# A change to a kernel

A Trainium2 kernel in raw Bass. Each change is traced through the code before it is run; then its result is given, and at the end why.

## The inputs

The reference program's inputs, by name, type and shape:

~~~text
x: float32 [8, 512, 512]
ctx_2048: float32 [8, 512, 1024]
itok_Bx1_68_817: int32 [8, 1]
mask_BxS2_ik0: int32 [8, 512]
g_xattn: float32 [2]
g_ffn: float32 [2]
L0_xattn_b: float32 [512]
L0_ffn_weight: float32 [512, 512]
L0_ffn_aux_weight1: float32 [512, 512]
L0_ffn_aux_weight2: float32 [512, 512]
L0_ffn_bias: float32 [512]
L1_xattn_b: float32 [1]
L1_ffn_w_gate: float32 [1536, 512]
L1_ffn_w_up: float32 [1536, 512]
L1_ffn_w_down: float32 [512, 1536]
~~~

## The kernel

This version passes the check below. Parts that the changes do not touch are left out, as marked.

~~~python
from contextlib import ExitStack
import concourse.bass as bass
import numpy as np
from concourse import mybir
F32 = mybir.dt.float32
F32R = mybir.dt.float32r
BF16 = mybir.dt.bfloat16
F16 = mybir.dt.float16
I32 = mybir.dt.int32
I16 = mybir.dt.int16
U16 = mybir.dt.uint16
ALU = mybir.AluOpType
ACT = mybir.ActivationFunctionType
AX = mybir.AxisListType
RMAX = bass.bass_isa.ReduceOp.max
P = 128
B, S, D = 8, 512, 512
T = S // P
C = D // P
# ... lines 20 to 35 stand in the diff
class Held:
    def __init__(self, sem):
        self.act, self.dve, self.pool, self.sp = (sem("held_" + e) for e in ("act", "dve", "pool", "sp"))
def bank_of(what):
    if what[0].endswith("_turn") and what[0] != "f_turn":
        return "ad"[what[2] % 2]
    if what[0] == "f_turn":
        return "a"
    return "d" if what[0] == "f_mm" and what[2] == 1 else None
def holds(what):
# ... lines 46 to 81 stand in the diff
        assert len(used) == len(set(used)), jobs
# ... lines 83 to 101 stand in the diff
        self.bi = None if pair is None else 2 * pair + par
        self.next_par = 0 if pair is None else 1 - par
        self.next_b = 0 if pair is None else (2 * pair + 1 if par == 0 else (2 * pair + 2) % B)
    def count(self, numbers, what, each=1, more=0):
        pre, per = numbers
        if self.bi is None:
            return OFF + each * pre[what] + more
        return self.bi * (each * len(per)) + each * (len(pre) + per[what]) + more + OFF
    def unit(self, u):
# ... lines 111 to 116 stand in the diff
    w_in = [sb(f"w_in{k}", [P, C, D], F32) for k in range(4)]
    w_leftT = sb("w_leftT", [P, C, P], F32)
    loaded = sem("w_loaded")
    turned = sem("w_turned")
    done = sem("w_done")
    moved = sem("w_moved")
    def pe_program(pe):
        pe.wait_ge(loaded, 16 * 4)
        for n in range(2 * C):
# ... lines 126 to 151 left out
def phase1(nc, sb, sem, held, dram, gates, banks, ident, w_ffn):
    iota = sb("iota", [P, S], F32)
    half = sb("half", [P, 1], F32)
    b0_row = sb("b0_row", [P, S], F32)
    b1_col = sb("b1_col", [P, 1], F32)
    ffn_bias = sb("ffn_bias", [P, D], F32)
    seq_i = sb("seq_i", [P, B], I32)
    seq_f = sb("seq_f", [P, B], F32)
    nbias = sb("nbias", [P, 2, 2, S], F32)
    x = sb("x", [P, 2, T, D], F32)
    kv = sb("kv", [P, 2, 2 * D], F32)
    kT = sb("kT", [P, 2, H0, S], F32R)
    v = sb("v", [P, 2, T, 3, D], BF16)
    v_rest = sb("v_rest", [P, D], F32)
    qT = [sb("q0T", [P, 2, H0, P], F32R), sb("q1T", [P, 2, H0, P], F32R)]
    parts = {j: sb("parts_" + j, [P, H0, 3, DH0], F32R) for j in ("q", "k")}
# ... lines 168 to 179 stand in the diff
    o_sb = [sb("o_sb0", [P, D], F32), sb("o_sb1", [P, D], F32)]
    ymax = sb("ymax", [P, T], F32)
    yall = dram["yall"]
    s_bank, pT_bank, o_bank, misc = banks[0:2], banks[2:4], banks[4:6], {"a": banks[6], "d": banks[7]}
    consts_in = sem("consts_in")
    gates_ready = sem("gates_ready")
    seq_ready = sem("seq_ready")
    x_in = [sem("x_in0"), sem("x_in1")]
    kv_in = [sem("kv_in0"), sem("kv_in1")]
    mask_in = sem("mask_in")
    x_store, y_store = sem("x_store"), sem("y_store")
# ... lines 191 to 193 left out
    exp_done = sem("exp_done")
    pT_ready = sem("pT_ready")
    hi_done = sem("hi_done")
    lo_done = sem("lo_done")
    pv_done = sem("pv_done")
    filled = {"a": sem("a_filled"), "d": sem("d_filled")}
    freed = {"a": sem("a_freed"), "d": sem("d_freed")}
    stats = {j: sem("stats_" + j) for j in NORMS}
    rs_step = {j: sem("rs_step_" + j) for j in NORMS}
    normed = {j: sem("normed_" + j) for j in NORMS}
    hi_part = {j: sem("hi_part_" + j) for j in parts}
    lo_part = {j: sem("lo_part_" + j) for j in parts}
    v_step = sem("v_step")
    end_step = [sem("end_step0"), sem("end_step1")]
    x_step = [sem("x_step0"), sem("x_step1")]
    f_tanh = sem("f_tanh")
    f_step = sem("f_step")
    y_max = sem("y_max")
# ... lines 212 to 214 left out
    def x_tile(place, j, t):
        if j == "q":
            layer, t = t
            par, t = (place.par, t) if layer else tile_of_q0(place, t)
        else:
            par = place.par
        return x[:, par, t, :]
    def emptied(what, place):
        if what[0] == "f_turn":
            return xnT[:, :, :].rearrange("p c i -> p (c i)"), misc["a"][:, :]
        kind, a, g = what
        bank = misc[bank_of(what)][0:ST, :].rearrange("p (k i) -> p k i", k=4)
        if kind == "k_turn":
            return kT[0:ST, place.next_par, 4 * g:4 * g + 4, P * a:P * a + P], bank
        layer, t = a
        t = t if layer else tile_of_q0(place, t)[1]
        return qT[layer][0:ST, t % 2, 4 * g:4 * g + 4, :], bank
    def wait_turned(eng, place, j, what):
        jobs = PROLOGUE if place.bi is None else JOBS
        turns = [w for w in jobs if w[0] == j + "_turn"]
        before = [w for w in turns if jobs.index(w) < jobs.index(what)]
        if not before and place.bi is None:
            return
        for k in "ad":
            w = [w for w in (before or turns) if bank_of(w) == k][-1]
            n = place.count(BANK_NO[k], w, 1, 1)
            eng.wait_ge(filled[k], n if before else n - len(BANK_NO[k][1]))
    def pe_job(pe, place, what):
        kind, k = what[0], bank_of(what)
        if kind in ("q_turn", "k_turn"):
            j, g = kind[0], what[2]
            if g == 0:
                no, w = (KV_NO, ("kv_split", what[1])) if j == "k" else (NORM_NO[j], ("norm", j, what[1]))
                pe.wait_ge(hi_part[j], place.count(no, w, 1, 1))
                pe.wait_ge(lo_part[j], place.count(no, w, 1, 1))
            pe.wait_ge(freed[k], place.count(BANK_NO[k], what))
            for n in range(4):
                h = 4 * g + n
                src = parts[j][:, h, :, :].bitcast(F32).rearrange("p a d -> p (a d)")
                last = nc.tensor.transpose(misc[k][0:ST, P * n:P * n + P], src, ident[:, :])
            last.then_inc(filled[k], 1)
        elif kind == "f_turn":
            pe.wait_ge(normed["f"], place.count(NORM_NO["f"], ("norm", "f", what[1]), 1, 1))
            pe.wait_ge(freed["a"], place.count(BANK_NO["a"], what))
            for c in range(C):
                last = nc.tensor.transpose(misc["a"][:, P * c:P * c + P], xn["f"][:, P * c:P * c + P], ident[:, :])
            last.then_inc(filled["a"], 1)
        elif kind == "f_mm":
            if what[2] == 0:
                pe.wait_ge(freed["a"], place.count(BANK_NO["a"], ("f_turn", what[1]), 1, 1))
                pe.wait_ge(freed["d"], place.count(BANK_NO["d"], ("f_mm", what[1], 1)))
            for c in range(2 * what[2], 2 * what[2] + 2):
                last = nc.tensor.matmul(misc["d"][:, :], xnT[:, c, :], w_ffn[:, c, :], start=(c == 0), stop=(c == C - 1))
            if what[2] == 1:
                last.then_inc(filled["d"], 1)
    def pe_scores(pe, place, u):
        _, layer, t, h = UNITS[u]
        if h == 0:
            job = t if layer else t - 1
            for k, g in (("a", G - 2), ("d", G - 1)):
                if job >= 0:
                    pe.wait_ge(freed[k], place.count(BANK_NO[k], ("q_turn", (layer, job), g), 1, 1))
                else:
                    pe.wait_ge(freed[k], place.bi * len(BANK_NO[k][1]) + (len(BANK_NO[k][0]) + OFF))
            if u == 0:
                pe.wait_ge(v_step, place.bi * (4 * T) + (4 * T + OFF))
        pe.wait_ge(exp_done, place.unit(u - 2))
        stacks = [2 * h, 2 * h + 1] if layer else [h]
        for n, k in enumerate(stacks):
            last = nc.tensor.matmul(s_bank[u % 2][:, :], qT[layer][0:ST, t % 2, k, :],
                                    kT[0:ST, place.par, k, :], start=(n == 0), stop=(n == len(stacks) - 1))
        last.then_inc(s_ready, 1)
    def pe_turn(pe, place, u):
        pe.wait_ge(exp_done, place.unit(u))
        pe.wait_ge(lo_done, place.unit(u - 2))
        for c in range(T):
            last = nc.tensor.transpose(pT_bank[u % 2][:, P * c:P * c + P], p[:, u % 2, P * c:P * c + P], ident[:, :])
        last.then_inc(pT_ready, 1)
    def pe_values(pe, place, u):
        k, layer, t, h = UNITS[u]
        dh = DH1 if layer else DH0
        if h == 0:
            was = SEGMENTS[k - 2]
            pe.wait_ge(end_step[was[0]], place.nth(3 * T, 3 * was[1] + 3 - (3 * T if k < 2 else 0)))
# ... lines 299 to 305 stand in the diff
    def pe_program(pe):
        for s in (s_ready, pT_ready, pv_done, *filled.values()):
            pe.sem_inc(s, OFF)
# ... lines 309 to 333 stand in the diff
            wait_turned(act, place, "k", what)
            split_high("k", kv[:, kc % 2, 0:D])
        elif bank_of(what) == "a":
            act.wait_ge(filled["a"], place.count(BANK_NO["a"], what, 1, 1))
            if kind == "f_turn":
                act.wait_ge(filled["d"], place.count(BANK_NO["d"], ("f_mm", what[1], 1)))
            out, bank = emptied(what, place)
            nc.scalar.activation(out, bank, ACT.Copy).then_inc(freed["a"], 1)
        elif kind == "f_out":
            act.wait_ge(freed["d"], place.count(BANK_NO["d"], ("f_mm", what[1], 1), 1, 1))
            nc.scalar.activation(f_out[:, :], f_out[:, :], ACT.Tanh).then_inc(f_tanh, 1)
    def high_and_low(j):
        if j == "k":
            return parts[j][:, :, 0:2, :], parts[j][:, :, 2, :]
        return parts[j][:, :, 0:3:2, :], parts[j][:, :, 1, :]
    def split_high(j, src):
        src = src.rearrange("p (h d) -> p h d", h=H0).unsqueeze(2).broadcast_to([P, H0, 2, DH0])
        nc.scalar.activation(high_and_low(j)[0], src, ACT.Copy).then_inc(hi_part[j], 1)
    def kv_loaded(place, kc):
        n = kc // 2 + 1
        return 16 * n if place.bi is None else place.bi * 32 + 16 * (2 + n)
    def act_exp(act, place, u):
        _, layer, t, h = UNITS[u]
        act.wait_ge(max_ready, place.unit(u))
        act.wait_ge(pT_ready, place.unit(u - 2))
        if h == 0:
            act.wait_ge(end_step[layer], place.nth(3 * T, 3 * t - 3))
        nc.scalar.activation(p[:, u % 2, :], s_bank[u % 2][:, :], ACT.Exp, bias=nmax[:, u % 4:u % 4 + 1], scale=-1.0,
# ... lines 362 to 386 stand in the diff
        dve.wait_ge(exp_done, place.unit(u - 4))
        dve.sem_inc(held.dve, 1)
        out = s_bank[u % 2][:, :]
        nc.vector.tensor_tensor_reduce(out, out, nbias[:, place.par, layer, :], 1.0, BIG, ALU.add, ALU.min,
# ... lines 391 to 398 stand in the diff
        if kind == "norm":
            j, t = what[1:]
            if j == "q" and t == (0, T - 1):
                par = place.next_par
                if place.bi is None:
                    dve.wait_ge(x_in[0], 16)
                else:
                    dve.wait_ge(x_in[par], place.pair * 16 + (16 if par else 32))
            elif j == "f":
                dve.wait_ge(x_step[0], place.nth(T, t + 1))
            elif j == "q" and t[0] == 1:
                dve.wait_ge(f_step, place.nth(2 * T, 2 * t[1] + 2))
            elif j == "y":
# ... lines 412 to 418 stand in the diff
            dve.wait_ge(filled["d"], place.count(BANK_NO["d"], what, 1, 1))
            out, bank = emptied(what, place)
            nc.vector.tensor_copy(out, bank).then_inc(freed["d"], 1)
        elif kind in ("end0", "end1"):
            layer, t = int(kind[3]), what[1]
            dh, heads = (DH1, H1) if layer else (DH0, H0)
            k, u = SEGMENTS.index((layer, t)), END[layer, t] - 1
            dve.wait_ge(exp_done, place.unit(u))
            nc.vector.reciprocal(rinv[layer][:, :], rsum[layer][:, t % 2, :]).then_inc(end_step[layer], 1)
            dve.wait_ge(end_step[layer], place.nth(3 * T, 3 * t + 1))
            nc.vector.tensor_scalar(rinv[layer][:, :], rinv[layer][:, :], gates[:, layer:layer + 1], None,
                                    ALU.mult).then_inc(end_step[layer], 1)
            dve.wait_ge(end_step[layer], place.nth(3 * T, 3 * t + 2))
            dve.wait_ge(pv_done, place.unit(u))
            dve.wait_ge(x_step[layer], place.nth(T, t))
            nc.vector.tensor_tensor(o_sb[layer][:, :].rearrange("p (h d) -> p h d", h=heads),
                                    o_bank[k % 2][:, :].rearrange("p (h d) -> p h d", h=heads),
                                    rinv[layer][:, :].unsqueeze(2).broadcast_to([P, heads, dh]),
                                    ALU.mult).then_inc(end_step[layer], 1)
        elif kind == "f_mm" and what[2] == 1:
            dve.wait_ge(filled["d"], place.count(BANK_NO["d"], what, 1, 1))
            dve.wait_ge(f_step, place.nth(2 * T, 2 * what[1]))
            nc.vector.tensor_tensor(f_out[:, :], misc["d"][:, :], ffn_bias[:, :], ALU.add).then_inc(freed["d"], 1)
        elif kind == "y_out":
            t = what[1]
            dve.wait_ge(normed["y"], place.count(NORM_NO["y"], ("norm", "y", t), 1, 1))
            nc.vector.tensor_reduce(yall[:, bass.ds(place.bi * T + t, 1)], xn["y"][:, :], AX.X, ALU.max,
                                    apply_absolute_value=True).then_inc(y_max, 1)
        elif kind == "bias":
            par = place.next_par
            col = seq_f[:, 0:1] if place.bi is None else seq_f[:, bass.ds(place.next_b, 1)]
            dve.wait_ge(mask_in, 16 if place.bi is None else place.bi * 16 + 32)
            nc.vector.tensor_scalar(nbias[:, par, 0, :], iota[:, :], col, MASK0, ALU.is_ge, ALU.mult).then_inc(bias_step, 1)
            nc.vector.tensor_scalar(nbias[:, par, 1, :], mask_row(par), -MASK1, MASK1, ALU.mult, ALU.add).then_inc(bias_step, 1)
            dve.wait_ge(bias_step, place.count(BIAS_NO, what, 4, 2))
            nc.vector.tensor_tensor(nbias[:, par, 0, :], nbias[:, par, 0, :], b0_row[:, :], ALU.subtract).then_inc(bias_step, 1)
            nc.vector.tensor_scalar(nbias[:, par, 1, :], nbias[:, par, 1, :], b1_col[:, 0:1], None,
                                    ALU.subtract).then_inc(bias_step, 1)
            dve.wait_ge(bias_step, place.count(BIAS_NO, what, 4, 4))
    def dve_program(dve):
        for s in (max_ready, lo_done, freed["d"], *stats.values(), y_max, bias_step):
            dve.sem_inc(s, OFF)
        for s in end_step:
            dve.sem_inc(s, OFF)
        dve.wait_ge(consts_in, N_CONSTS)
        nc.vector.tensor_copy(seq_f[:, :], seq_i[:, :]).then_inc(seq_ready, 1)
        nc.vector.memset(half[:, :], -0.5).then_inc(seq_ready, 1)
        dve.wait_ge(seq_ready, 2)
# ... lines 467 to 482 stand in the diff
        nc.gpsimd.tensor_tensor(low, src.rearrange("p (h d) -> p h d", h=H0), high[:, :, 0, :].bitcast(F32),
# ... lines 484 to 516 stand in the diff
            split_low(pool, place, "k", KV_NO, what, kv[:, kc % 2, 0:D])
            vals, out = kv[:, kc % 2, D:2 * D], v[:, place.next_par, kc]
            if place.bi is not None:
                pool.wait_ge(pv_done, place.unit(-1))
            pool.sem_inc(held.pool, 1)
            nc.gpsimd.tensor_scalar(out[:, 0, :], vals, 1.0, 1.0, ALU.mult, ALU.mult).then_inc(v_step, 1)
            pool.wait_ge(v_step, place.count(KV_NO, what, 4, 1))
            nc.gpsimd.tensor_tensor(v_rest[:, :], vals, out[:, 0, :], ALU.subtract).then_inc(v_step, 1)
            pool.wait_ge(v_step, place.count(KV_NO, what, 4, 2))
            pool.sem_inc(held.pool, 1)
            nc.gpsimd.tensor_scalar(out[:, 1, :], v_rest[:, :], 1.0, 1.0, ALU.mult, ALU.mult).then_inc(v_step, 1)
            pool.wait_ge(v_step, place.count(KV_NO, what, 4, 3))
            nc.gpsimd.tensor_tensor(out[:, 2, :], v_rest[:, :], out[:, 1, :], ALU.subtract).then_inc(v_step, 1)
            pool.wait_ge(v_step, place.count(KV_NO, what, 4, 4))
        elif kind in ("end0", "end1"):
            layer, t = int(kind[3]), what[1]
            xt = x[:, place.par, t, :]
            pool.wait_ge(end_step[layer], place.nth(3 * T, 3 * t + 3))
            nc.gpsimd.tensor_tensor(xt, xt, o_sb[layer][:, :], ALU.add).then_inc(x_step[layer], 1)
        elif kind == "f_out":
            t = what[1]
            xt = x[:, place.par, t, :]
            pool.wait_ge(f_tanh, place.nth(T, t + 1))
            pool.sem_inc(held.pool, 1)
            nc.gpsimd.tensor_scalar(f_out[:, :], f_out[:, :], gates[:, 2:3], 1.0, ALU.mult, ALU.mult).then_inc(f_step, 1)
# ... lines 542 to 559 stand in the diff
        return ap.partition_broadcast(P)
    def sp_program(sp):
        sp.sem_inc(x_store, 16)
        sp.sem_inc(y_store, 16)
        sp.dma_start(iota[:, :], dram["iota"].partition_broadcast(P)).then_inc(consts_in, 16)
        sp.dma_start(b0_row[:, :], dram["L0_xattn_b"].partition_broadcast(P)).then_inc(consts_in, 16)
        sp.dma_start(b1_col[:, :], dram["L1_xattn_b"].partition_broadcast(P)).then_inc(consts_in, 16)
        sp.dma_start(ffn_bias[:, :], dram["L0_ffn_bias"].partition_broadcast(P)).then_inc(consts_in, 16)
        sp.dma_start(seq_i[:, :], dram["itok_Bx1_68_817"].rearrange("b o -> (b o)").partition_broadcast(P)).then_inc(consts_in, 16)
# ... lines 569 to 572 left out
        for kc in range(T):
            load_kv(sp, Place(), kc)
        with sp.Fori(0, B // 2) as pair:
            for par in (0, 1):
                place = Place(pair, par)
                sp.wait_ge(x_store, place.bi * (16 * T) + 16)
                sp.wait_ge(x_step[1], place.nth(T, 0))
                sp.dma_start(x[:, 1 - par, :, :], rows(dram["x"], place.next_b)).then_inc(x_in[1 - par], 16)
                sp.wait_ge(max_ready, place.unit(-1))
                sp.dma_start(mask_row(1 - par), dram["mask_BxS2_ik0"][place.next_b].partition_broadcast(P)).then_inc(mask_in, 16)
                for what in JOBS:
                    if what[0] == "kv_split":
                        load_kv(sp, place, what[1])
                    elif what[0] == "y_out":
                        t = what[1]
                        sp.wait_ge(x_step[1], place.nth(T, t + 1))
                        sp.dma_start(dram["x_mid"][place.bi * T + t], x[:, par, t, :]).then_inc(x_store, 16)
                        sp.wait_ge(normed["y"], place.count(NORM_NO["y"], ("norm", "y", t), 1, 1))
                        sp.dma_start(dram["y_mid"][place.bi * T + t], xn["y"][:, :]).then_inc(y_store, 16)
        sp.wait_ge(x_store, 16 * (B * T + 1))
        sp.wait_ge(y_store, 16 * (B * T + 1))
    def load_kv(sp, place, kc):
        if place.bi is not None or kc >= 2:
            what = ("kv_split", kc)
            sp.wait_ge(hi_part["k"], place.count(KV_NO, what, 1, -1))
            sp.sem_inc(held.sp, 1)
            sp.wait_ge(v_step, place.count(KV_NO, what, 4, -4))
        sp.dma_start(kv[:, kc % 2, :], dram["ctx_2048"][place.next_b, P * kc:P * kc + P, :]).then_inc(kv_in[kc % 2], 16)
    return pe_program, act_program, dve_program, pool_program, sp_program
I = 1536
N_BLK = B * S // 512
# ... lines 604 to 614 left out
class Turns:
    def __init__(self, nc, sb, sem, held, name, banks, ident):
# ... lines 617 to 620 left out
        self.scale = sb(name + "_scale", [P, 2, D // WBLK], F32)
# ... lines 622 to 632 left out
    def quantise_x(self, dve, n, half_n, k, x_inv):
        dve.wait_ge(self.loaded[k], 16 * half_n + 16)
        self.nc.vector.tensor_scalar(self.raw[:, k, :], self.raw[:, k, :], x_inv[:, 0:1], ROUND,
                                     ALU.mult, ALU.add).then_inc(self.quantised, 1)
    def quantise_w(self, dve, n, half_n, n4, k):
        size, scale, inv = self.size[:, k, :], self.scale[:, k, :], self.inv[:, k, :]
# ... lines 639 to 643 left out
        self.nc.vector.tensor_scalar(scale, size, 1.0 / WMAX, TINY, ALU.mult, ALU.max).then_inc(self.w_step, 1)
        dve.wait_ge(self.w_step, n4 + 2 + OFF)
        self.nc.vector.reciprocal(inv, scale).then_inc(self.w_step, 1)
        dve.wait_ge(self.w_step, n4 + 3 + OFF)
        blocks = self.raw[:, k, :].rearrange("p (b w) -> p b w", w=WBLK)
        self.nc.vector.tensor_tensor(blocks, blocks, inv.unsqueeze(2).broadcast_to([P, D // WBLK, WBLK]),
                                     ALU.mult).then_inc(self.w_step, 1)
# ... lines 651 to 653 left out
    def restore_x(self, pool, n, k):
# ... lines 655 to 657 left out
        self.nc.gpsimd.tensor_scalar(self.src[:, k, :], self.raw[:, k, :], -ROUND, 1.0, ALU.add,
                                     ALU.mult).then_inc(self.restored, 1)
    def restore_w(self, pool, n, k):
        pool.wait_ge(self.quantised, n + 1 + OFF)
        pool.wait_ge(self.turned, n - 1 + OFF)
        self.nc.gpsimd.tensor_tensor(self.src[:, k, :].rearrange("p (b w) -> p b w", w=WBLK),
                                     self.raw[:, k, :].rearrange("p (b w) -> p b w", w=WBLK),
                                     self.scale[:, k, :].unsqueeze(2).broadcast_to([P, D // WBLK, WBLK]),
                                     ALU.mult).then_inc(self.restored, 1)
# ... lines 667 to 673 left out
    def put_high(self, act, n, k, out):
        act.wait_ge(self.turned, n + 1 + OFF)
        act.sem_inc(self.held.act, 1)
        self.nc.scalar.activation(out, self.banks[k][:, :].rearrange("p (c i) -> p c i", i=P),
                                  ACT.Copy).then_inc(self.high, 1)
    def put_low(self, dve, n, k, out, high):
        dve.wait_ge(self.high, n + 1 + OFF)
        self.nc.vector.tensor_tensor(out, self.banks[k][:, :].rearrange("p (c i) -> p c i", i=P),
                                     high.bitcast(F32), ALU.subtract).then_inc(self.low, 1)
    def start(self, engines):
        for eng, s in (("dve", self.quantised), ("dve", self.w_step), ("dve", self.low), ("pool", self.restored),
                       ("pe", self.turned), ("act", self.high)):
            if eng in engines:
                engines[eng].sem_inc(s, OFF)
class Scales:
# ... lines 689 to 694 left out
    def mult(self, dve, out, a, b):
        self.then(dve, self.nc.vector.tensor_scalar(out[:, 0:1], a[:, 0:1], b if isinstance(b, float) else b[:, 0:1],
                                                    None, ALU.mult))
    def scale(self, dve, scale, size, unit, c):
# ... lines 699 to 702 left out
def quantised_products(nc, sb, sem, held, dram, banks, ident, sc, w_hl, name, acc_name, gate_q, weights, gates):
# ... lines 704 to 735 left out
    def sp_program(sp):
# ... lines 737 to 742 left out
        def block(blk, par):
            items = {s: rest for s, *rest in x_items(blk, 1 - par)}
# ... lines 745 to 759 left out
    def pe_program(pe):
# ... lines 761 to 769 left out
        def block(blk, par):
            items = {s: rest for s, *rest in x_items(blk, 1 - par)}
# ... lines 772 to 788 left out
    def act_program(act):
# ... lines 790 to 800 left out
        def block(blk, par):
            items = {s: rest for s, *rest in x_items(blk, 1 - par)}
            for s in range(PAIRS):
# ... lines 804 to 813 left out
                if up:
# ... lines 815 to 817 left out
                    nc.scalar.activation(gq, work[:, s % 2, :], ACT.Copy, scale=sc["gate_c"][:, 0:1]).then_inc(gate_done, 1)
                    act.wait_ge(gate_done, u + 1 + OFF)
                    act.sem_inc(held.act, 1)
                    nc.scalar.activation(work[:, s % 2, :], gq, ACT.Sigmoid, scale=sc["gate_scale"][:, 0:1]).then_inc(sigmoid_done, 1)
        each_block(act, block)
    def dve_program(dve):
# ... lines 824 to 843 left out
        def block(blk, par):
            items = {s: rest for s, *rest in x_items(blk, 1 - par)}
            for s in range(PAIRS):
# ... lines 847 to 855 left out
                if up:
                    dve.wait_ge(gate_done, u + 1 + OFF)
                    dve.wait_ge(sig_step, 2 * u + 2 + OFF)
                    nc.vector.tensor_tensor(work[:, s % 2, :], gate_q[:, bass.ds(u, 1), :].rearrange("p a i -> p (a i)"),
                                            work[:, s % 2, :], ALU.mult).then_inc(g2_done, 1)
# ... lines 861 to 877 left out
    def pool_program(pool):
# ... lines 879 to 890 left out
        def block(blk, par):
            items = {s: rest for s, *rest in x_items(blk, 1 - par)}
# ... lines 893 to 914 left out
def product_sizes(nc, sb, sem, held, dram, banks, ident, sc, w_hl, gate_q, gates):
# ... lines 916 to 939 left out
    def sp_program(sp):
# ... lines 941 to 945 left out
        def load(n, slot):
            sp.dma_start(up_f[:, slot, :].rearrange("p (u i) -> p u i", u=2),
                         dram["up"][bass.ds(2 * n, 2)].rearrange("u p i -> p u i")).then_inc(up_in[slot], 16)
# ... lines 949 to 963 left out
    def act_program(act):
# ... lines 965 to 970 left out
        def group(n, par, two):
# ... lines 972 to 974 left out
            nc.scalar.activation(work[:, par, :], gq(n), ACT.Sigmoid, scale=sc["gate_scale"][:, 0:1]).then_inc(sigmoid_done, 1)
            act.wait_ge(up_in[par], 16 * two + 16)
            act.wait_ge(stored[par], 16 * two + 16)
            nc.scalar.activation(up_q[:, par, :], up_f[:, par, :], ACT.Copy, scale=sc["up_c"][:, 0:1]).then_inc(up_quantised, 1)
            act.wait_ge(g2_done, n + 1 + OFF)
            act.sem_inc(held.act, 1)
            nc.scalar.activation(gq(n), work[:, par, :], ACT.Copy, scale=sc["g2_c"][:, 0:1]).then_inc(g2_quantised, 1)
        each_group(act, group)
    def dve_program(dve):
# ... lines 984 to 993 left out
        def group(n, par, two):
            dve.wait_ge(sig_step, 2 * n + 2 + OFF)
            nc.vector.tensor_tensor(work[:, par, :], gq(n), work[:, par, :], ALU.mult).then_inc(g2_done, 1)
            dve.wait_ge(g2_quantised, n + 1 + OFF)
            dve.wait_ge(up_quantised, n + 1 + OFF)
            nc.vector.tensor_tensor(up_f[:, par, :], gq(n), up_q[:, par, :], ALU.mult).then_inc(o_done, 1)
# ... lines 1000 to 1157 left out
def build(nc, dram):
    with ExitStack() as ctx:
# ... lines 1160 to 1163 left out
        sb = buffers(ctx)
# ... lines 1165 to 1169 left out
        banks = [ctx.enter_context(nc.psum_tensor(f"bank{k}", [P, 512], F32)) for k in range(8)]
# ... lines 1171 to 1212 left out
~~~

## The check

Each version is built for the chip and then run in the instruction-level simulator with its race detector on. The run must end, and the outputs must be finite and agree with the reference within bounds. A version can fail by a data race, a semaphore race, a deadlock, NaN or inf, wrong values, a read of memory that it has not written, or a refusal by the build. The simulator fills memory that was never written with NaN and refuses most reads of bytes that still belong to an earlier tile. The race detector takes semaphore waits and drains, with what follows from them, as order. Queue order serves between TensorE's matmuls and transposes, except in the row-tile case below; on another engine it does not order a compute instruction's write after an earlier compute instruction's read, whatever the distance. It also counts as data races, when nothing orders them, two engines on one PSUM bank and 32-partition quadrant, reads included; two matmuls from different row tiles of one tiling mode into one bank and quadrant; and two Pool instructions in which different Q7 cores both read or both write the same 16 partitions, the cores being counted from each operand's start partition. A wait on an engine's compute instruction covers its earlier compute instructions. Most reads of SBUF or PSUM bytes last written under another tensor's name are refused, padding included.

## Change 1, to the kernel above

~~~diff
--- before.py
+++ after.py
@@ -20,16 +20,16 @@
 H0, H1 = 16, 8
 DH0, DH1 = D // H0, D // H1
 G = H0 // 4
-OFF = 4
+OFF = 8
 EPS = 1e-5
 MASK0, MASK1 = 1e12, 1e30
 BIG = 3e38
-SEGMENTS = [(0, 0), (0, 1), (1, 0), (0, 2), (0, 3), (1, 1), (1, 2), (1, 3)]
+SEGMENTS = [(layer, t) for layer in (0, 1) for t in range(T)]
 UNITS = [(k, layer, t, h) for k, (layer, t) in enumerate(SEGMENTS) for h in range(H1 if layer else H0)]
 NU = len(UNITS)
 START = {seg: next(u for u, x in enumerate(UNITS) if x[0] == k) for k, seg in enumerate(SEGMENTS)}
 END = {seg: START[seg] + (H1 if seg[0] else H0) for seg in SEGMENTS}
-LAG_T, LAG_LO, LAG_PV = 1, 2, 3
+LAG_T, LAG_LO, LAG_PV = 2, 3, 4
 ST = 3 * DH0
 NORMS = ("q", "f", "y")
 Q_SCALE = (-DH0 ** -0.5, -DH1 ** -0.5)
@@ -46,36 +46,45 @@
     return "d" if what[0] == "f_mm" else bank_of(what)
 def schedule():
     at = {}
+    def free_from(slot, bank):
+        while any(holds(w) == bank for k in (-1, 0, 1) for w in at.get(slot + k, [])):
+            slot += 1
+        return slot
     def put(slot, *what):
         at.setdefault(slot, []).append(what)
+    def norm(slot, j, t):
+        put(slot, "norm", j, t)
+        put(slot + 1, "norm2", j, t)
+        put(slot + 3, "xn", j, t)
+    def queries(slot, t, turn):
+        norm(slot, "q", t)
+        put(slot + 4, "q_split", t)
+        for g in range(G):
+            turn = free_from(turn, "ad"[g % 2])
+            put(turn, "q_turn", t, g)
     for t in range(T):
         e = END[0, t] + LAG_PV
         put(e, "end0", t)
-        put(e + 1, "norm", "f", t)
-        put(e + 3, "f_turn", t)
-        put(e + 4, "f_mm", t, 0)
-        put(e + 5, "f_mm", t, 1)
-        put(e + 7, "f_out", t)
-        put(e + 8, "norm", "q", (1, t))
-        for g in range(G):
-            put(e + 10 + g // 2, "q_turn", (1, t), g)
+        norm(e + 2, "f", t)
+        put(e + 6, "f_turn", t)
+        put(e + 8, "f_mm", t, 0)
+        put(e + 9, "f_mm", t, 1)
+        put(e + 11, "f_out", t)
         e = END[1, t] + LAG_PV
         put(e, "end1", t)
-        put(e + 1, "norm", "y", t)
-        put(e + 2, "y_out", t)
-        s = (START[0, t + 1] if t + 1 < T else NU) - 8
-        put(s, "norm", "q", (0, t))
-        for g in range(G):
-            put(s + 3 + g // 2, "q_turn", (0, t), g)
+        norm(e + 2, "y", t)
+        put(e + 6, "y_out", t)
+    for t, slot in enumerate((2, 12, 28, NU - 10)):
+        queries(slot, (0, t), slot + 6)
+    for t in range(T):
+        slot = END[0, t] + LAG_PV + (13 if t else 17)
+        queries(slot, (1, t), max(slot + 6, END[1, t - 2] + 1 if t >= 2 else 0))
     put(30, "bias")
     for kc in range(T):
-        slot = 20 + 14 * kc
+        slot = 16 + 16 * kc
         put(slot, "kv_split", kc)
-        slot += 3
         for g in range(G):
-            slot += 1
-            while any(holds(w) == "ad"[g % 2] for w in at.get(slot, [])):
-                slot += 1
+            slot = free_from(slot + (0 if g else 6), "ad"[g % 2])
             put(slot, "k_turn", kc, g)
     for jobs in at.values():
         used = [holds(w) for w in jobs if holds(w)]
@@ -83,19 +92,22 @@
     return at
 AT = schedule()
 JOBS = [w for s in sorted(AT) for w in AT[s]]
-STEPS = max(AT) + 2
+WRAP = max(AT) + 2 - NU
+assert all(w[0] in ("end1", "y_out") or w[1] == "y" for s, jobs in AT.items() if s >= NU - 1 for w in jobs)
 PROLOGUE = [("bias",)]
 for _kc in range(T):
     PROLOGUE += [("kv_split", _kc)] + [("k_turn", _kc, g) for g in range(G)]
-PROLOGUE += [("norm", "q", (0, T - 1))] + [("q_turn", (0, T - 1), g) for g in range(G)]
+PROLOGUE += [("norm", "q", (0, T - 1)), ("norm2", "q", (0, T - 1)), ("xn", "q", (0, T - 1)), ("q_split", (0, T - 1))] + [("q_turn", (0, T - 1), g) for g in range(G)]
 def number(want):
     return tuple({w: n for n, w in enumerate(w for w in jobs if want(w))} for jobs in (PROLOGUE, JOBS))
 BANK_NO = {k: number(lambda w: bank_of(w) == k) for k in "ad"}
 NORM_NO = {j: number(lambda w: w[:2] == ("norm", j)) for j in NORMS}
 KV_NO = number(lambda w: w[0] == "kv_split")
 BIAS_NO = number(lambda w: w[0] == "bias")
-def jobs_at(slot):
-    return [w for w in AT.get(slot - 1, []) if bank_of(w)] + [w for w in AT.get(slot, []) if not bank_of(w)]
+def emptying_at(slot):
+    return [w for w in AT.get(slot - 1, []) if bank_of(w)]
+def others_at(slot):
+    return [w for w in AT.get(slot, []) if not bank_of(w)]
 class Place:
     def __init__(self, pair=None, par=0):
         self.pair, self.par = pair, par
@@ -111,6 +123,25 @@
         return self.bi * NU + (u + 1 + OFF)
     def nth(self, per, k):
         return self.bi * per + (k + OFF)
+def run_slots(eng, slot):
+    def batch(now, after):
+        for s in range(WRAP, NU):
+            slot(s, now, None)
+        for s in range(WRAP):
+            slot(s, after, now)
+    for s in range(WRAP):
+        slot(s, Place(0, 0), None)
+    with eng.Fori(0, B // 2 - 1) as pair:
+        batch(Place(pair, 0), Place(pair, 1))
+        batch(Place(pair, 1), Place(pair + 1, 0))
+    pair = B // 2 - 1
+    batch(Place(pair, 0), Place(pair, 1))
+    batch(Place(pair, 1), None)
+def units_at(s, now, before, lag=0):
+    place, u = (now, s - lag) if s >= lag else (before, s - lag + NU)
+    return [(place, u)] if place else []
+def steps_at(s, now, before, jobs_at=lambda s: AT.get(s, [])):
+    return [(before, w) for w in jobs_at(s + NU) if before] + [(now, w) for w in jobs_at(s) if now]
 def tile_of_q0(place, t):
     return (place.par, t + 1) if t + 1 < T else (place.next_par, 0)
 def fold_weights(nc, sb, sem, dram, banks, ident, w_ffn):
@@ -168,12 +199,12 @@
     xn = {j: sb("xn_" + j, [P, D], F32) for j in NORMS}
     stat = {j: sb("stat_" + j, [P, 6], F32) for j in NORMS}
     mv = {j: sb("mv_" + j, [P, 2], F32) for j in NORMS}
-    rstd = {j: sb("rstd_" + j, [P, 3], F32) for j in NORMS}
+    rstd = {j: sb("rstd_" + j, [P, 4], F32) for j in NORMS}
     xnT = sb("xnT", [P, C, P], F32)
     f_out = sb("f_out", [P, D], F32)
     p = sb("p", [P, 2, S], F32)
-    pT_hi = sb("pT_hi", [P, 3, S], F16)
-    pT_lo = sb("pT_lo", [P, 2, S], F16)
+    pT_hi = sb("pT_hi", [P, 4, S], F16)
+    pT_lo = sb("pT_lo", [P, 3, S], F16)
     nmax = sb("nmax", [P, 4], F32)
     rsum = [sb("rsum0", [P, 2, H0], F32), sb("rsum1", [P, 2, H1], F32)]
     rinv = [sb("rinv0", [P, H0], F32), sb("rinv1", [P, H1], F32)]
@@ -299,7 +330,7 @@
         pe.wait_ge(lo_done, place.unit(u))
         terms = [(c, part, n) for c in range(T) for part, n in ((0, 0), (0, 1), (0, 2), (1, 0), (1, 1))]
         for i, (c, part, n) in enumerate(terms):
-            pT = pT_lo[:, u % 2, :] if part else pT_hi[:, u % 3, :]
+            pT = pT_lo[:, u % 3, :] if part else pT_hi[:, u % 4, :]
             last = nc.tensor.matmul(o_bank[k % 2][:, dh * h:dh * h + dh], pT[:, P * c:P * c + P],
                                     v[:, place.par, c, n, dh * h:dh * h + dh], start=(i == 0), stop=(i == len(terms) - 1))
         last.then_inc(pv_done, 1)
@@ -309,25 +340,35 @@
         pe.wait_ge(consts_in, N_CONSTS)
         for what in PROLOGUE:
             pe_job(pe, Place(), what)
-        with pe.Fori(0, B // 2) as pair:
-            for par in (0, 1):
-                place = Place(pair, par)
-                for s in range(STEPS):
-                    if s < NU:
-                        pe_scores(pe, place, s)
-                    if 0 <= s - LAG_T < NU:
-                        pe_turn(pe, place, s - LAG_T)
-                    for what in AT.get(s, []):
-                        pe_job(pe, place, what)
-                    if 0 <= s - LAG_PV < NU:
-                        pe_values(pe, place, s - LAG_PV)
+        def slot(s, now, before):
+            for place, u in units_at(s, now, before):
+                pe_scores(pe, place, u)
+            for place, u in units_at(s, now, before, LAG_PV):
+                pe_values(pe, place, u)
+            for place, u in units_at(s, now, before, LAG_T):
+                pe_turn(pe, place, u)
+            for place, what in steps_at(s, now, before):
+                pe_job(pe, place, what)
+        run_slots(pe, slot)
     def act_job(act, place, what):
         kind = what[0]
-        if kind == "norm" and what[1] in parts:
-            j = what[1]
-            act.wait_ge(normed[j], place.count(NORM_NO[j], what, 1, 1))
-            wait_turned(act, place, j, what)
-            split_high(j, xn[j][:, :])
+        if kind == "q_split":
+            act.wait_ge(normed["q"], place.count(NORM_NO["q"], ("norm", "q", what[1]), 1, 1))
+            wait_turned(act, place, "q", what)
+            split_high("q", xn["q"][:, :])
+        elif kind == "xn":
+            j, t = what[1:]
+            n, what = NORM_NO[j], ("norm", j, t)
+            if j in parts:
+                act.wait_ge(lo_part[j], place.count(n, what))
+            elif j == "f":
+                act.wait_ge(filled["a"], place.count(BANK_NO["a"], ("f_turn", (t - 1) % T), 1, 1 - (len(BANK_NO["a"][1]) if t == 0 else 0)))
+            else:
+                act.wait_ge(y_max, place.count(n, what))
+                act.wait_ge(y_store, place.bi * (16 * T) + 16 * (t + 1))
+            act.wait_ge(rs_step[j], place.count(n, what, 4, 4))
+            nc.scalar.activation(xn[j][:, :], x_tile(place, j, t), ACT.Identity, bias=rstd[j][:, 3:4],
+                                 scale=rstd[j][:, 2:3]).then_inc(normed[j], 1)
         elif kind == "kv_split":
             kc = what[1]
             act.wait_ge(kv_in[kc % 2], kv_loaded(place, kc))
@@ -362,25 +403,25 @@
                              accum_out=rsum[layer][:, t % 2, h:h + 1]).then_inc(exp_done, 1)
     def act_hi(act, place, u):
         act.wait_ge(pT_ready, place.unit(u))
-        act.wait_ge(pv_done, place.unit(u - 3))
-        nc.scalar.activation(pT_hi[:, u % 3, :], pT_bank[u % 2][:, :], ACT.Copy).then_inc(hi_done, 1)
+        act.wait_ge(pv_done, place.unit(u - 4))
+        nc.scalar.activation(pT_hi[:, u % 4, :], pT_bank[u % 2][:, :], ACT.Copy).then_inc(hi_done, 1)
     def act_program(act):
-        for s in (exp_done, hi_done, freed["a"], *hi_part.values(), f_tanh):
+        for s in (exp_done, hi_done, freed["a"], *hi_part.values(), *normed.values(), f_tanh):
             act.sem_inc(s, OFF)
         act.wait_ge(consts_in, N_CONSTS)
         nc.scalar.activation(gates[:, :], gates[:, :], ACT.Tanh).then_inc(gates_ready, 1)
         for what in PROLOGUE:
             act_job(act, Place(), what)
-        with act.Fori(0, B // 2) as pair:
-            for par in (0, 1):
-                place = Place(pair, par)
-                for s in range(STEPS):
-                    if s < NU:
-                        act_exp(act, place, s)
-                    if 0 <= s - LAG_T < NU:
-                        act_hi(act, place, s - LAG_T)
-                    for what in jobs_at(s):
-                        act_job(act, place, what)
+        def slot(s, now, before):
+            for place, u in units_at(s, now, before):
+                act_exp(act, place, u)
+            for place, u in units_at(s, now, before, LAG_T):
+                act_hi(act, place, u)
+            for place, what in steps_at(s, now, before, emptying_at):
+                act_job(act, place, what)
+            for place, what in steps_at(s, now, before, others_at):
+                act_job(act, place, what)
+        run_slots(act, slot)
     def dve_max(dve, place, u):
         _, layer, t, h = UNITS[u]
         dve.wait_ge(s_ready, place.unit(u))
@@ -391,8 +432,8 @@
                                        nmax[:, u % 4:u % 4 + 1]).then_inc(max_ready, 1)
     def dve_lo(dve, place, u):
         dve.wait_ge(hi_done, place.unit(u))
-        dve.wait_ge(pv_done, place.unit(u - 2))
-        nc.vector.tensor_tensor(pT_lo[:, u % 2, :], pT_bank[u % 2][:, :], pT_hi[:, u % 3, :],
+        dve.wait_ge(pv_done, place.unit(u - 3))
+        nc.vector.tensor_tensor(pT_lo[:, u % 3, :], pT_bank[u % 2][:, :], pT_hi[:, u % 4, :],
                                 ALU.subtract).then_inc(lo_done, 1)
     def dve_job(dve, place, what):
         kind = what[0]
@@ -412,7 +453,9 @@
                 dve.wait_ge(x_step[1], place.nth(T, t + 1))
             dve.wait_ge(normed[j], place.count(NORM_NO[j], what))
             nc.vector.bn_stats(stat[j][:, :], x_tile(place, j, t)).then_inc(stats[j], 1)
-            dve.wait_ge(stats[j], place.count(NORM_NO[j], what, 2, 1))
+        elif kind == "norm2":
+            j, t = what[1:]
+            dve.wait_ge(stats[j], place.count(NORM_NO[j], ("norm", j, t), 2, 1))
             dve.sem_inc(held.dve, 1)
             nc.vector.bn_aggr(mv[j][:, :], stat[j][:, :]).then_inc(stats[j], 1)
         elif bank_of(what) == "d" and kind != "f_mm":
@@ -467,16 +510,16 @@
         dve.wait_ge(gates_ready, 1)
         for what in PROLOGUE:
             dve_job(dve, Place(), what)
-        with dve.Fori(0, B // 2) as pair:
-            for par in (0, 1):
-                place = Place(pair, par)
-                for s in range(STEPS):
-                    if s < NU:
-                        dve_max(dve, place, s)
-                    if 0 <= s - LAG_LO < NU:
-                        dve_lo(dve, place, s - LAG_LO)
-                    for what in jobs_at(s):
-                        dve_job(dve, place, what)
+        def slot(s, now, before):
+            for place, u in units_at(s, now, before):
+                dve_max(dve, place, u)
+            for place, u in units_at(s, now, before, LAG_LO):
+                dve_lo(dve, place, u)
+            for place, what in steps_at(s, now, before, emptying_at):
+                dve_job(dve, place, what)
+            for place, what in steps_at(s, now, before, others_at):
+                dve_job(dve, place, what)
+        run_slots(dve, slot)
     def split_low(pool, place, j, numbers, what, src):
         pool.wait_ge(hi_part[j], place.count(numbers, what, 1, 1))
         high, low = high_and_low(j)
@@ -484,33 +527,25 @@
                                 ALU.subtract).then_inc(lo_part[j], 1)
     def pool_job(pool, place, what):
         kind = what[0]
-        if kind == "norm":
+        if kind == "norm2":
             j, t = what[1:]
-            n = NORM_NO[j]
+            n, what = NORM_NO[j], ("norm", j, t)
             pool.wait_ge(stats[j], place.count(n, what, 2, 2))
             pool.wait_ge(normed[j], place.count(n, what))
             pool.sem_inc(held.pool, 1)
             nc.gpsimd.tensor_scalar(rstd[j][:, 0:1], mv[j][:, 1:2], EPS, None, ALU.add).then_inc(rs_step[j], 1)
-            pool.wait_ge(rs_step[j], place.count(n, what, 3, 1))
+            pool.wait_ge(rs_step[j], place.count(n, what, 4, 1))
             nc.gpsimd.tensor_tensor(rstd[j][:, 1:2], rstd[j][:, 0:1], half[:, :], ALU.pow).then_inc(rs_step[j], 1)
-            pool.wait_ge(rs_step[j], place.count(n, what, 3, 2))
+            pool.wait_ge(rs_step[j], place.count(n, what, 4, 2))
             pool.sem_inc(held.pool, 1)
             nc.gpsimd.tensor_scalar(rstd[j][:, 2:3], rstd[j][:, 1:2], Q_SCALE[t[0]] if j == "q" else 1.0, None,
                                     ALU.mult).then_inc(rs_step[j], 1)
-            pool.wait_ge(rs_step[j], place.count(n, what, 3, 3))
-            if j in parts:
-                pool.wait_ge(lo_part[j], place.count(n, what))
-            elif j == "f":
-                pool.wait_ge(filled["a"], place.count(BANK_NO["a"], ("f_turn", (t - 1) % T), 1, 1 - (len(BANK_NO["a"][1]) if t == 0 else 0)))
-            else:
-                pool.wait_ge(y_max, place.count(n, what))
-                pool.wait_ge(y_store, place.bi * (16 * T) + 16 * (t + 1))
+            pool.wait_ge(rs_step[j], place.count(n, what, 4, 3))
             pool.sem_inc(held.pool, 1)
-            nc.gpsimd.tensor_scalar(xn[j][:, :], x_tile(place, j, t), mv[j][:, 0:1], rstd[j][:, 2:3], ALU.subtract,
-                                    ALU.mult).then_inc(normed[j], 1)
-            if j in parts:
-                pool.wait_ge(normed[j], place.count(n, what, 1, 1))
-                split_low(pool, place, j, n, what, xn[j][:, :])
+            nc.gpsimd.tensor_scalar(rstd[j][:, 3:4], mv[j][:, 0:1], rstd[j][:, 2:3], -1.0, ALU.mult,
+                                    ALU.mult).then_inc(rs_step[j], 1)
+        elif kind == "q_split":
+            split_low(pool, place, "q", NORM_NO["q"], ("norm", "q", what[1]), xn["q"][:, :])
         elif kind == "kv_split":
             kc = what[1]
             pool.wait_ge(kv_in[kc % 2], kv_loaded(place, kc))
@@ -542,18 +577,16 @@
             pool.wait_ge(f_step, place.nth(2 * T, 2 * t + 1))
             nc.gpsimd.tensor_tensor(xt, xt, f_out[:, :], ALU.add).then_inc(f_step, 1)
     def pool_program(pool):
-        for s in (*rs_step.values(), *normed.values(), *lo_part.values(), v_step, *x_step, f_step):
+        for s in (*rs_step.values(), *lo_part.values(), v_step, *x_step, f_step):
             pool.sem_inc(s, OFF)
         pool.wait_ge(seq_ready, 2)
         pool.wait_ge(gates_ready, 1)
         for what in PROLOGUE:
             pool_job(pool, Place(), what)
-        with pool.Fori(0, B // 2) as pair:
-            for par in (0, 1):
-                place = Place(pair, par)
-                for s in range(STEPS):
-                    for what in AT.get(s, []):
-                        pool_job(pool, place, what)
+        def slot(s, now, before):
+            for place, what in steps_at(s, now, before):
+                pool_job(pool, place, what)
+        run_slots(pool, slot)
     def rows(ap, b):
         return ap[b].rearrange("(t p) d -> p t d", p=P)
     def spread(ap, n):
~~~

### Trace

1. Hunks in order.
- OFF goes 4→8. SEGMENTS becomes all layer 0 tiles, then all layer 1 tiles. Lags become 2, 3, 4.
- `schedule()` gains `free_from`, `norm`, `queries`, and new slots for f, y, q, k turns on banks a and d.
- STEPS gives way to WRAP with an assert. PROLOGUE has split norm jobs. `jobs_at` splits in two.
- `run_slots`, `units_at`, `steps_at` overlap the tail of one batch with the next.
- `rstd` gets 4 columns, `pT_hi` 4 slots, `pT_lo` 3 slots.
- PE, ACT, DVE and Pool loops become slot functions. In PE, values come before turn.
- `xn` moves from Pool to ACT as Identity with bias `rstd[:,3:4]`. `normed` is now incremented by ACT. `rs_step` counts 4 per norm.

2. Units. NU = 4·16 + 4·8 = 96. START[0,t] = 16t and END[0,t] = 16t+16. START[1,t] = 64, 72, 80, 88, with END eight later.

3. Fixed slots. end0 lands at 20, 36, 52, 68. norm f: 22, 38, 54, 70. xn f: 25, 41, 57, 73. f_turn: 26, 42, 58, 74. f_mm 0: 28, 44, 60, 76, and f_mm 1: 29, 45, 61, 77. f_out: 31, 47, 63, 79. end1: 76, 84, 92, 100. norm y starts at 78, 86, 94, 102, and y_out is at 82, 90, 98, 106. So max(AT) = 106 and WRAP = 12.

4. Do the layer 0 queries arrive in time? (0,0) has norm at 2 and turns at 8, 8, 10, 10, emptied by 11; tile 1 is scored from 16. (0,1) turns at 18, 18, 20, 20 for slot 32. (0,2) starts at 34. The f_turn at 26 and f_mm at 44 leave room before slot 48. (0,3) has norm at 86 and turns at 92, 92, 94, 94. The assert about slots ≥ 95 therefore holds, and the last emptying is at slot 95, inside the batch.

5. Do layer 1 queries (1,0) and (1,1) arrive? Starts are 16+4+17 = 37 and 32+4+13 = 49, with turns from 43 and 55. They are needed at 64 and 72. For (1,1), g0 on a checks 54..56, free, so 55; g1 on d is 55; g2 on a from 55 goes to 57, whose neighbour 58 holds f_turn, so it moves to 60. g3 on d then faces f_mm at 60 and 61 and lands at 63. That is ahead of 72.

6. Query (1,2): slot = 48+4+13 = 65, turn = max(71, END[1,0]+1 = 73) = 73. The f jobs were put first. g0 on a: slot 73 has neighbour 74 with `f_turn`; 74 and 75 also see it; 76 checks 75..77, where only f_mm holds a bank, and `holds` gives that bank d. So g0 is at 76. g1 on d from 76: f_mm holds d at 76 and 77, so 76, 77 and 78 fail; g1 is at 79. g2 on a from 79: a was last held at 76, so 79. g3 on d from 79: 79 is held by g1, 80 has it as a neighbour, so g3 is at 81. The k turns are placed after the queries and cannot move these.

7. Who needs g3? `pe_scores` for u = START[1,2] = 80 has h == 0, layer 1, job = 2. It executes `pe.wait_ge(freed[k], place.count(BANK_NO[k], ("q_turn", (layer, job), g), 1, 1))` with ("d", G-1), which is g = 3. The count is exact: frees on d up to and including that turn's own.

8. Can that free occur? `freed["d"]` for this turn comes from DVE's `tensor_copy`, after `filled["d"]`. The latter is incremented by the PE transpose of g3, issued by the PE `slot` function at s = 81. PE at s = 80 runs scores first, so the wait has slot 81 behind it. No other instruction adds the missing increment: later d jobs in the order come after g3 on the same PE queue. In batch 0 slot 80 is in `batch(Place(pair, 0), ...)`, since run_slots first runs 0..11 and then 12..95. PE waits for itself through DVE. The queue is in order, so nothing later is issued.

9. Is the same true of (1,3)? Slot 64+4+13 = 81, turn 87: g0 and g1 at 87, g2 and g3 at 89. Unit 88 waits for g2 and g3 at slot 88. A second cycle of the same form stands there, even without any f job in the way.

10. Does anything fail before slot 80? Pipeline: at slot s PE runs scores(s), values(s-4), turn(s-2). Values need lo_done(s-4), which DVE gives in slot s-1. Turn needs exp_done(s-2). ACT exp(s) needs pT_ready(s-2), issued by PE in slot s after values. This flows. `pT_hi` slot u%4 is guarded by pv_done(u-4), and `pT_lo` u%3 by pv_done(u-3).

11. The moved norm. `rstd[:,3:4]` is written by Pool before `rs_step` reaches 4n+4, and ACT waits for that count. Overwriting `rstd` waits on `normed`. `mv` is overwritten by `bn_aggr` after `bn_stats` has waited on `normed`, which follows Pool's last read. For q, the ACT write of xn waits on `lo_part`, and Pool's `split_low` waits `hi_part`, which follows the ACT write. Operands are SBUF [P,1] scalars, which the Trainium skill's ScalarE page allows for scale and bias. Sum: (x·rstd) − mean·rstd, the same value.

12. x tiles. Pool's later addition at end0 waits on end_step, which waits on exp_done, and that covers ACT's earlier read of x. SP reloads the other half only after waiting `normed["y"]` for t = 3. No race is found on the way. Space grows by about 2 KiB of f16 slots. Left-out lines of Scales and products are untouched.

13. Weighing. The cycle at slot 80 of the first batch is fixed by integers and holds on every schedule; slot 88 would be a second. Races were checked and closed before it. The assert in `schedule` only compares banks inside a slot, so it does not stop the build. The forecast is that the run halts with PE at unit 80.

Verdict before the run: it deadlocks (chance of passing: 4 in 100).

### Result

The version failed with a data race.

~~~text
RaceCondition: Single-core race (core 0)
READ(parts_k) without proper synchronization with prior op WRITE(parts_k) which is Activation instruction #183, but this READ is only synchronized with Activation instructions through #178.
Prior Instruction I-1230 : ACT Activation wait:S[d_filled]>=R[Activation_tmp_966] out=[dt.float32r@parts_k_set:[[1536, 128], [96, 16], [1, 64]]] in=[dt.float32@kv_set+1024:[[2048, 128], [32, 16], [0, 2], [1, 32]], 0, 1, 0] func=ActivationFunctionType.Copy  update:S[hi_part_k]++1
Current Instruction I-6611 :  PE Matmult wait:S[d_freed]>=R[PE_tmp_6501] out=[dt.float32@bank7_set:[[512, 96], [1, 128]]] in=[dt.float32@ident_set:[[128, 128], [1, 128]], dt.float32@parts_k_set+384:[[1536, 128], [1, 96]]] start_tensor_calc=True stop_tensor_calc=True is_transpose=True tile_size=(128, 128) tile_position=(0, 0) 
~~~

## Trying a fix

The message: PE's transpose reads `parts_k` at 384, head 4, so `k_turn` g 1 on `bank7`, unordered after ACT's `hi_part_k` write. `schedule()` places `kv_split` 2 at 48 and 3 at 64. The turns of (1,1) and `f_turn` push chunk 2's turns to 62, 65, 65, 67. In JOBS `kv_split` 3 precedes three of them, so `wait_turned` counts only earlier turns and ACT overwrites parts still unread. The layer 1 query slots set this off. A repair must finish chunk 2 before 64. Steps 8 and 9 found a second slip there: turns of (1,2) and (1,3) come too late. Emptying follows the next slot's exp, so they must end by 78 and 86. Moving these queries earlier cures both; delaying `kv_split` would cure only one.

~~~diff
--- before.py
+++ after.py
@@ -78,6 +78,6 @@
         queries(slot, (0, t), slot + 6)
     for t in range(T):
-        slot = END[0, t] + LAG_PV + (13 if t else 17)
-        queries(slot, (1, t), max(slot + 6, END[1, t - 2] + 1 if t >= 2 else 0))
+        slot = END[0, t] + LAG_PV + (12 if t else 17)
+        queries(slot, (1, t), max(slot + 4, END[1, t - 2] - 2 if t >= 2 else 0))
     put(30, "bias")
     for kc in range(T):
~~~

Turns of (1,1) become 52, 52, 54, 54; (1,2) 70, 70, 72, 72; (1,3) 84, 84, 86, 86. Chunk 2 then turns at 56, 56, 60, 63, before 64; chunk 3 ends at 81. Turns at 70 are emptied after exp 71, which follows the last read of (1,0). A split and its turn may share a slot, but ACT and Pool reach that split without PE's job. Unrun later batches and left-out uses of `OFF` remain the risk; passing is likelier. Chance of passing: 77 in 100.

The patched version passed the check.

The run confirms that `parts_k` no longer races and that every batch ends without deadlock; it was not run on a chip. The patch cures the fault. "A repair must finish chunk 2 before 64" is too strong: `kv_split` 3 could move instead. "Emptying follows the next slot's exp" and "emptied after exp 71" hold for bank a only: DVE empties bank d, after `dve_max` of the next slot's unit, whose wait on `s_ready` gives the same limits and the same order after the last read of (1, 0). For (1, 1) and (1, 3) it gives up the slots between split and first turn. Nothing asserts the one-slot margin of 63 against 64; `slot = 16 + 16 * kc` could follow the previous turn.

## Why change 1 failed

The rule that decides the case is in `wait_turned`: `if jobs.index(w) < jobs.index(what)`. Split 3 waits only for turns ahead of it in `JOBS`, and PE waits on `hi_part` only `if g == 0`. By the code nothing orders the overwrite and the reads at slot 65, so a chip could transpose chunk 3's values into chunk 2's `kT` (not run).

Before change 1 the order of slots protected these lines: the turns of chunks 0, 1 and 2 end at 27, 43 and 56, ahead of splits at 34, 48 and 62.

The trace in hindsight. Step 6 says "The k turns are placed after the queries and cannot move these" and stops; no step places the k turns themselves. Step 12's "No race is found on the way" was thus unchecked for `parts_k`, and step 13's "Races were checked and closed before it" is false for the same reason.

The deadlock of steps 7 to 9 stands in the code, but no run shows it, since the race is met at slots 64 and 65 of the first batch. Step 13 ranked it first by missing that. The patched version has neither fault: the turns of (1, 2) end at 72 and those of (1, 3) at 86, each at least two slots before the first unit that needs them.

Step 5's "turns from 43" is off: 43 neighbours the `f_turn` at 42, so the first turn is at 44.

To carry over. When a schedule places jobs by searching for free slots and the waits are derived from job order, list the final slots of every reader of a shared buffer against the next writer's slot, for all job kinds, including those placed last.
